# A change to a kernel

A Trainium2 kernel in raw Bass. Each change is traced through the code before it is run; then its result is given, and at the end why.

## The inputs

From the reference program:

~~~python
kernel_name = 'mk_gnn_preln_d2_gnn_r32_6c996a'
~~~

The reference program's inputs, by name, type and shape:

~~~text
x: float32 [50000, 160]
src: int32 [25000]
dst: int32 [25000]
edge_attr_16: float32 [25000, 16]
edge_attr_3: float32 [25000, 3]
edge_attr_4: float32 [25000, 4]
edge_attr_64: float32 [25000, 64]
node_vec1: float32 [50000, 1]
L0_gnn_gamma_s: float32 [64]
L0_gnn_beta_s: float32 [64]
L0_gnn_gamma_v: float32 [32]
L0_gnn_Ws_src: float32 [64, 64]
L0_gnn_Wv_src: float32 [32, 32]
L0_gnn_Ws_dst: float32 [64, 64]
L0_gnn_Wv_dst: float32 [32, 32]
L0_gnn_W_rbf: float32 [16, 224]
L0_gnn_W_alpha: float32 [96, 64]
L0_gnn_alpha_dot: float32 [1, 4, 16]
L0_gnn_Ws_val: float32 [96, 64]
L0_gnn_Wv_val: float32 [128, 32]
L0_gnn_Wg: float32 [64, 32]
L0_gnn_w2_ss: float32 [64]
L0_gnn_w2_sv: float32 [64]
L0_gnn_w2_vs: float32 [32]
L0_gnn_w2_vv0: float32 [32]
L0_gnn_w2_vv1: float32 [32]
L0_gnn_Ws_vlin: float32 [96, 64]
L0_gnn_Wv_vlin: float32 [128, 32]
L0_gnn_Wps: float32 [64, 64]
L0_gnn_Wpv: float32 [32, 32]
L1_gnn_ln1_w0: float32 [64]
L1_gnn_ln1_b0: float32 [64]
L1_gnn_ln1_w1: float32 [32]
L1_gnn_ln2_w0: float32 [64]
L1_gnn_ln2_b0: float32 [64]
L1_gnn_ln2_w1: float32 [32]
L1_gnn_msrc_ws: float32 [64, 64]
L1_gnn_msrc_wv: float32 [32, 32]
L1_gnn_mdst_ws: float32 [64, 64]
L1_gnn_mdst_bs: float32 [64]
L1_gnn_mdst_wv: float32 [32, 32]
L1_gnn_rw1: float32 [64, 64]
L1_gnn_rb1: float32 [64]
L1_gnn_rg1: float32 [64]
L1_gnn_rbe1: float32 [64]
L1_gnn_rw2: float32 [64, 64]
L1_gnn_rb2: float32 [64]
L1_gnn_rg2: float32 [64]
L1_gnn_rbe2: float32 [64]
L1_gnn_rw3: float32 [64, 224]
L1_gnn_roff: float32 [224]
L1_gnn_lin_ws: float32 [96, 128]
L1_gnn_lin_bs: float32 [128]
L1_gnn_lin_wv: float32 [128, 32]
L1_gnn_alpha_dot: float32 [8, 8]
L1_gnn_proj_ws: float32 [64, 64]
L1_gnn_proj_bs: float32 [64]
L1_gnn_proj_wv: float32 [32, 32]
L1_gnn_f1_ws: float32 [64, 192]
L1_gnn_f1_bs: float32 [192]
L1_gnn_f1_wv: float32 [32, 64]
L1_gnn_f2_ws: float32 [128, 64]
L1_gnn_f2_bs: float32 [64]
L1_gnn_f2_wv: float32 [64, 32]
~~~

## The kernel

This version passes the check below. Parts that the changes do not touch are left out, as marked.

~~~python
from contextlib import ExitStack
import numpy as np
import concourse.bass as bass
from concourse import mybir
F32 = mybir.dt.float32
I32 = mybir.dt.int32
U32 = mybir.dt.uint32
ALU = mybir.AluOpType
ACT = mybir.ActivationFunctionType
AX_X = mybir.AxisListType.X
P = 128
C0, C1 = 64, 32
CV = 3 * C1
D = C0 + CV
WN = 2 * C0 + 3 * C1
EG = 4
NG = 8
FG = 4
RING = 2
# ... lines 20 to 44 left out
class Tick:
    def __init__(self, eng, sem, step=0, per_step=0, before=0):
        self.eng, self.sem, self.step, self.per_step, self.before = eng, sem, step, per_step, before
        self.n = 0
    def mark(self, instruction):
        instruction.then_inc(self.sem, 1)
        self.n += 1
        return self.n
    def wait(self, n):
        self.eng.wait_ge(self.sem, self.step * self.per_step + (self.before + n))
    def link(self, instruction):
        self.wait(self.mark(instruction))
    def done(self):
        self.wait(self.n)
    def close(self):
        assert self.n == self.per_step, (self.n, self.per_step)
# ... lines 61 to 85 left out
def prepare(nc, io, w, flags, T):
    with ExitStack() as ctx:
        sem = lambda n: ctx.enter_context(nc.semaphore(n))
        loaded, vec, pe_done = sem("prep_loaded"), sem("prep_vec"), sem("prep_pe")
# ... lines 90 to 94 left out
        with nc.Block() as block:
            @block.sync
            def _(sp):
# ... lines 98 to 101 left out
                sp.dma_start(flags["src"][:, 0:T], io["src"]).then_inc(loaded, 16)
# ... lines 103 to 105 left out
            def _(pe):
# ... lines 107 to 112 left out
                pe.wait_ge(vec, 2)
                nc.tensor.matmul(ps[0:65, 0, 0:256], c["b0"], c["s"], start=True, stop=True).then_inc(pe_done, 1)
            @block.vector
            def _(dve):
                t = Tick(dve, vec, 0, 0)
# ... lines 118 to 150 left out
                d, src = flags["dst"], flags["src"]
                t.mark(v.memset(d[:, T:T + EG], 0))
                t.mark(v.memset(src[:, T:T + EG], 0))
                t.mark(v.memset(flags["same"][:, 0:1], 0.0))
                t.mark(v.memset(flags["nxt"][:, T - 1:T], 0.0))
                t.link(v.tensor_copy(dstf[:], d[:, 0:T]))
                t.mark(v.tensor_tensor(flags["same"][:, 1:T], dstf[:, 1:T], dstf[:, 0:T - 1], ALU.is_equal))
# ... lines 158 to 166 left out
                t.link(v.tensor_tensor(flags["row"][:, 0:T], end[:], dstf[:], ALU.add))
# ... lines 168 to 170 left out
def nodes(nc, io, w, N_STEPS):
    with ExitStack() as ctx:
        sb = lambda n, s: ctx.enter_context(nc.sbuf_tensor(n, s, F32))
        sem = lambda n: ctx.enter_context(nc.semaphore(n))
# ... lines 175 to 187 left out
        x_in = [sem("n_x_in0"), sem("n_x_in1")]
        vec, filled, fill_out = sem("n_vec"), sem("n_filled"), sem("n_fill_out")
        negm_ready, u_ready, gv_ready = sem("n_negm_ready"), sem("n_u_ready"), sem("n_gv_ready")
        r_ready, out_ready = sem("n_r_ready"), sem("n_out_ready")
        x1_out, g_out = sem("n_x1_out"), sem("n_g_out")
# ... lines 193 to 198 left out
        with nc.Block() as block:
            @block.sync
            def _(sp):
# ... lines 202 to 212 left out
                with sp.Fori(0, PAIRS - 1) as i:
# ... lines 214 to 236 left out
            def dve_step(dve, step, b, half):
                v = nc.vector
                t = Tick(dve, vec, step, STEP)
# ... lines 240 to 274 left out
            def _(act):
                with act.Fori(0, PAIRS) as i:
# ... lines 277 to 281 left out
            def _(dve):
                for j in range(NG):
                    nc.vector.tensor_copy(fill[:, j], w["l1"]["fill"]).then_inc(filled, 1)
                with dve.Fori(0, PAIRS) as i:
# ... lines 286 to 289 left out
def edges(nc, io, w, flags, T, layer, vals, logits):
    H = (4, 8)[layer]
    SW, VW = C0 // H, C1 // H
    STEPS = T // EG
# ... lines 294 to 299 left out
    with ExitStack() as ctx:
        name = lambda n: f"e{layer}_{n}"
        sb = lambda n, s, dt=F32: ctx.enter_context(nc.sbuf_tensor(name(n), s, dt))
        pb = lambda n, s: ctx.enter_context(nc.psum_tensor(name(n), s, F32))
        sem = lambda n: ctx.enter_context(nc.semaphore(name(n)))
        rows = sb("rows", [P, EG, 2, D])
        index = sb("index", [P, 2 * EG], I32)
# ... lines 307 to 309 left out
        turned = sb("turned", [P, RING, 3 * P])
        msg = sb("msg", [P, RING, D])
        prod = sb("prod", [P, RING, 352])
# ... lines 313 to 316 left out
        tp = pb("tp", [P, RING, 512])
        mm = pb("mm", [P, RING, 512])
        o1 = pb("o1", [P, RING, 512])
        if layer == 0:
            o2 = pb("o2", [P, RING, 512])
            val = sb("val", [P, EG, 224])
            val_ready, hc_ready = sem("val_ready"), sem("hc_ready")
        else:
# ... lines 325 to 336 left out
            norm_ready, h_ready, z_ready = sem("norm_ready"), sem("h_ready"), sem("z_ready")
            zt_ready, ht_ready, r_ready = sem("zt_ready"), sem("ht_ready"), sem("r_ready")
        gathered = [sem(f"gathered{j}") for j in range(EG)]
        rad_ready, pool_gate, index_ready = sem("rad_ready"), sem("pool_gate"), sem("index_ready")
        tp_ready, tp_moved, mm_ready = sem("tp_ready"), sem("tp_moved"), sem("mm_ready")
        msg_ready, prod_ready, ab_ready = sem("msg_ready"), sem("prod_ready"), sem("ab_ready")
        value_ready, kept, logit_ready = sem("value_ready"), sem("kept"), sem("logit_ready")
        vec, zeroed, gate_pe, y_ready = sem("vec"), sem("zeroed"), sem("gate_pe"), sem("y_ready")
# ... lines 345 to 349 left out
        with nc.Block() as block:
            @block.sync
            def _(sp):
                def load(g):
                    if layer == 0:
                        sp.dma_start(rad_in[:], io["attr16"][:, bass.ds(g * (EG * P), EG * P)]).then_inc(rad_ready, 16)
                    else:
                        sp.dma_start(rad_in[0:64], io["attr64"][:, bass.ds(g * (EG * P), EG * P)]).then_inc(rad_ready, 16)
# ... lines 358 to 360 left out
                with sp.Fori(0, STEPS - 1) as g:
# ... lines 362 to 367 left out
            def _(pool):
                def hold(s, value):
                    pool.wait_ge(s, value)
                    pool.sem_inc(pool_gate, 1)
                bound = pool.to_reg(io["rows"] - 1)
                with pool.Fori(0, STEPS) as g:
                    for j in range(EG):
                        hold(gathered[j], 32 * g)
                    nc.gpsimd.tensor_copy(index[:, 0:EG], flags["src"][:, bass.ds(g * EG, EG)]).then_inc(index_ready, 1)
                    nc.gpsimd.tensor_copy(index[:, EG:2 * EG], flags["dst"][:, bass.ds(g * EG, EG)]).then_inc(index_ready, 1)
                    hold(index_ready, 2 * g + 2)
                    hold(tp_ready, U * g + EG)
                    for j in range(EG):
                        for s in range(2):
                            at = index[:, s * EG + j:s * EG + j + 1].bitcast(U32)
                            nc.gpsimd.indirect_dma_start(rows[:, j, s], None, table,
                                                         bass.IndirectOffsetOnAxis(ap=at, axis=0),
                                                         bounds_check=bound).then_inc(gathered[j], 16)
            @block.tensor
            def _(pe):
                pe.sem_inc(tp_ready, TP_GRANT)
                pe.sem_inc(mm_ready, TWO)
                pe.wait_ge(zeroed, 4)
                def turn(g, u):
                    kind, j = KINDS[u // EG], u % EG
                    pe.wait_ge(tp_moved, U * g + u + 1)
                    if kind == "A":
                        if layer == 0:
                            pe.wait_ge(gathered[j], 32 * g + 32)
                        else:
                            pe.wait_ge(norm_ready, EG * g + j + 1)
                        src, cuts = rows[:, j].rearrange("p s c -> p (s c)"), (0, 128, 256, 320)
                    elif kind == "B":
                        pe.wait_ge(prod_ready, EG * g + j + 1 + TWO)
                        src, cuts = prod[:, j % RING], (0, 128, 256, 352)
                    else:
                        pe.wait_ge(val_ready, EG * g + j + 1 + TWO)
                        src, cuts = val[:, j], (0, 128, 224)
                    for c in range(len(cuts) - 1):
                        n = cuts[c + 1] - cuts[c]
                        last = nc.tensor.transpose(tp[0:n, u % RING, c * P:(c + 1) * P], src[:, cuts[c]:cuts[c + 1]], w["ident"])
                    last.then_inc(tp_ready, 1)
                def multiply(g, u):
                    kind, j, q = KINDS[u // EG], u % EG, u % RING
                    T0, T1, T2 = (turned[:, q, c * P:(c + 1) * P] for c in range(3))
                    pe.wait_ge(tp_moved, U * g + u + 1 + TWO)
                    if kind == "A":
# ... lines 415 to 419 left out
                        o = mm[:, j % RING]
# ... lines 421 to 426 left out
                    elif kind == "B":
                        pe.wait_ge(val_ready if layer == 0 else value_ready, EG * g + j + 1)
                        o = o1[:, j % RING]
# ... lines 430 to 436 left out
                    else:
                        pe.wait_ge(value_ready, EG * g + j + 1)
                        o = o2[:, j % RING]
# ... lines 440 to 442 left out
                def radial(g):
                    for n, (inp, wt) in enumerate(((rad_in, l["r1"]), (h1, l["r2"]))):
# ... lines 445 to 453 left out
                        pe.sem_inc(gate_pe, 1)
                        pe.wait_ge(ht_ready, 2 * g + n)
                        pe.sem_inc(gate_pe, 1)
# ... lines 457 to 459 left out
                with pe.Fori(0, STEPS) as g:
                    if layer == 1:
                        radial(g)
                    turn(g, 0)
                    for u in range(U):
                        if u + 1 < U:
                            turn(g, u + 1)
                        multiply(g, u)
            @block.scalar
            def _(act):
                act.sem_inc(tp_moved, TWO)
                def move(g, u):
                    n = 2 if KINDS[u // EG] == "C" else 3
                    act.wait_ge(tp_ready, U * g + u + 1 + TP_GRANT)
                    act.wait_ge(mm_ready, U * g + u + 1)
                    nc.scalar.copy(turned[:, u % RING, 0:n * P], tp[:, u % RING, 0:n * P]).then_inc(tp_moved, 1)
                def after(g, u):
                    kind, j = KINDS[u // EG], u % EG
                    act.wait_ge(mm_ready, U * g + u + 1 + TWO)
                    if kind == "A":
                        act.wait_ge(prod_ready, EG * g + j + 1)
                        nc.scalar.copy(msg[:, j % RING], mm[:, j % RING, 0:D]).then_inc(msg_ready, 1)
                    elif kind == "B":
                        o = o1[:, j % RING]
                        act.wait_ge(logit_ready, g)
                        if layer == 0:
                            act.wait_ge(tp_ready, U * g + 2 * EG + j + 1)
# ... lines 487 to 492 left out
                    else:
                        act.wait_ge(kept, g)
                        nc.scalar.activation(heads(j)[:, :, 0:SW], o2[:, j % RING, 0:C0].rearrange("p (h c) -> p h c", h=H),
# ... lines 496 to 501 left out
                with act.Fori(0, STEPS) as g:
# ... lines 503 to 505 left out
                    move(g, 0)
                    for u in range(U):
                        if u + 1 < U:
                            move(g, u + 1)
                        after(g, u)
            @block.vector
            def _(dve):
                v = nc.vector
                dve.sem_inc(prod_ready, TWO)
                dve.sem_inc(value_ready, TWO)
                if layer == 0:
                    dve.sem_inc(val_ready, TWO)
                for q in range(RING):
# ... lines 519 to 522 left out
                else:
# ... lines 524 to 527 left out
                    t = Tick(dve, vec, 0, 0)
# ... lines 529 to 570 left out
                def products(t, g, j):
                    dve.wait_ge(msg_ready, EG * g + j + 1)
                    dve.wait_ge(tp_ready, U * g + EG + j - 1 + TP_GRANT if j >= 2 else U * g + EG + j + 3)
                    dve.wait_ge(prod_ready, EG * g + j + TWO)
                    m, ww, x = msg[:, j % RING], mm[:, j % RING, D:D + WN], prod[:, j % RING]
# ... lines 576 to 642 left out
                with dve.Fori(0, STEPS) as g:
                    t = Tick(dve, vec, g, STEP, before)
                    t.link(v.tensor_copy(yg[:], y[:, bass.ds(g * EG, EG), :]))
# ... lines 646 to 652 left out
                    for j in range(EG):
                        dve.wait_ge(ab_ready, EG * g + j + 1)
                        o = o1[:, j % RING]
# ... lines 656 to 670 left out
                    v.tensor_reduce(logits[:, bass.ds(g * EG, EG), :], act_a[:].rearrange("p j (h c) -> p j h c", h=H),
                                    AX_X, ALU.add).then_inc(logit_ready, 1)
                    if layer == 0:
                        for j in range(EG):
                            dve.wait_ge(hc_ready, EG * g + j + 1)
                            dve.wait_ge(value_ready, EG * g + j + TWO)
                            o = o2[:, j % RING]
# ... lines 678 to 682 left out
                    v.tensor_copy(vals[:, bass.ds(g * EG, EG), :], value[:]).then_inc(kept, 1)
                    t.close()
def softmax(nc, w, flags, T, layer, logits):
    H = (4, 8)[layer]
    DEN_EPS = (1e-16, 1e-12)[layer]
    with ExitStack() as ctx:
        name = lambda n: f"s{layer}_{n}"
        sb = lambda n, s, dt=F32: ctx.enter_context(nc.sbuf_tensor(name(n), s, dt))
        sem = lambda n: ctx.enter_context(nc.semaphore(name(n)))
# ... lines 692 to 701 left out
        turned = ctx.enter_context(nc.psum_tensor(name("turned"), [P, 2 * H, P], F32))
        keys_t = ctx.enter_context(nc.psum_tensor(name("keys_t"), [P, 2, P], F32))
        vec, wide_ready, turned_ready = sem("vec"), sem("wide_ready"), sem("turned_ready")
        shifted, exp_ready = sem("shifted"), sem("exp_ready")
        ths = [P, T, H]
        with nc.Block() as block:
            @block.tensor
            def _(pe):
                for n in range(3):
                    pe.wait_ge(wide_ready, n + 1)
                    src, out = (keys, keys_t) if n == 0 else (wide, turned)
                    for k in range(2 if n == 0 else 2 * H):
                        last = nc.tensor.transpose(out[:, k], src[:, k], w["ident"])
                    last.then_inc(turned_ready, 1)
            @block.scalar
            def _(act):
                act.wait_ge(shifted, 1)
                nc.scalar.activation(logits[:].rearrange("p t h -> p (t h)"), fwd[:].rearrange("p t h -> p (t h)"),
                                     ACT.Exp).then_inc(exp_ready, 1)
            @block.vector
            def _(dve):
                v = nc.vector
                t = Tick(dve, vec)
                first, last, mid = flags["first"], flags["last"], flags["mid"]
                for n, key in enumerate(("head", "tail")):
                    k = v.tensor_copy(keys[:, n], flags[key][:].to_broadcast([P, P]))
                k.then_inc(wide_ready, 1)
                t.mark(v.tensor_scalar(neg_same[:], flags["same"][:], 1.0, BIG, ALU.subtract, ALU.mult))
                t.mark(v.tensor_scalar(neg_nxt[:], flags["nxt"][:], 1.0, BIG, ALU.subtract, ALU.mult))
                t.mark(v.tensor_scalar(ends[:], flags["nxt"][:], -1.0, 1.0, ALU.mult, ALU.add))
                t.mark(v.tensor_scalar(open_[:], first[:, T - 1:T], -1.0, 1.0, ALU.mult, ALU.add))
                dve.wait_ge(turned_ready, 1)
                for q, key in enumerate(("head", "tail")):
                    for n in range(2):
                        t.mark(v.tensor_scalar(eq[:, q, n], keys_t[:, n], flags[key][:], None, ALU.is_equal))
                t.done()
                t.mark(v.tensor_scalar(neg_eq[:], eq[:], 1.0, BIG, ALU.subtract, ALU.mult))
                if layer == 0:
                    t.mark(v.tensor_copy(flags["tt"][:], eq[:, 1, 1]))
                    t.link(v.tensor_tensor(work[:, 0], eq[:, 1, 1], w["low"], ALU.mult))
                    t.link(v.tensor_reduce(flags["tail_row"][:], work[:, 0], AX_X, ALU.max))
                    t.link(v.scalar_tensor_tensor(open_[:], flags["tail_row"][:], SKIP, flags["tail"][:], ALU.mult, ALU.add))
                    t.link(v.tensor_copy(flags["tail_at"][:], open_[:]))
                    t.link(v.tensor_scalar(open_[:], first[:, T - 1:T], -1.0, 1.0, ALU.mult, ALU.add))
                def across(nth, op_mask, masks, op):
                    v.tensor_copy(wide[:].rearrange("p (n h) c -> p n h c", n=2),
                                  edge[:].unsqueeze(3).to_broadcast([P, 2, H, P])).then_inc(wide_ready, 1)
                    dve.wait_ge(turned_ready, nth)
                    for q in range(2):
                        for n in range(2):
                            t.link(v.tensor_tensor(work[:], turned[:, n * H:(n + 1) * H],
                                                   masks[:, q, n].unsqueeze(1).to_broadcast([P, H, P]), op_mask))
                            t.link(v.tensor_reduce(part[:, q, n], work[:], AX_X, op))
                    t.link(v.tensor_tensor(whole[:], part[:, :, 0], part[:, :, 1], op))
                def combine():
                    bc = lambda f: f[:].unsqueeze(2).to_broadcast(ths)
                    t.link(v.tensor_tensor(total[:], total[:], bc(mid), ALU.mult))
                    for q, f in enumerate((first, last)):
                        t.link(v.tensor_tensor(fwd[:], whole[:, q].unsqueeze(1).to_broadcast(ths), bc(f), ALU.mult))
                        t.link(v.tensor_tensor(total[:], total[:], fwd[:], ALU.add))
                for h in range(H):
                    k = t.mark(v.tensor_tensor_scan(fwd[:, :, h], neg_same[:], logits[:, :, h], -BIG, ALU.add, ALU.max))
                for h in range(H):
                    t.wait(k - H + 1 + h)
                    t.mark(v.tensor_tensor_scan(total[:, ::-1, h], neg_nxt[:, ::-1], fwd[:, ::-1, h], -BIG, ALU.add, ALU.max))
                t.done()
                t.mark(v.tensor_copy(edge[:, 0], total[:, 0]))
                t.link(v.tensor_copy(edge[:, 1], total[:, T - 1]))
                across(2, ALU.add, neg_eq, ALU.max)
                combine()
                v.tensor_tensor(fwd[:], logits[:], total[:], ALU.subtract).then_inc(shifted, 1)
                dve.wait_ge(exp_ready, 1)
                for h in range(H):
                    t.mark(v.tensor_tensor_scan(fwd[:, :, h], flags["same"][:], logits[:, :, h], 0.0, ALU.mult, ALU.add))
                t.done()
                t.link(v.tensor_tensor(fwd[:], fwd[:], ends[:].unsqueeze(2).to_broadcast(ths), ALU.mult))
                for h in range(H):
                    t.mark(v.tensor_tensor_scan(total[:, ::-1, h], flags["nxt"][:, ::-1], fwd[:, ::-1, h], 0.0, ALU.mult, ALU.add))
                t.done()
                t.mark(v.tensor_scalar(edge[:, 0], total[:, 0], open_[:], None, ALU.mult))
                t.link(v.tensor_copy(edge[:, 1], total[:, T - 1]))
                across(3, ALU.mult, eq, ALU.add)
                combine()
                t.link(v.tensor_scalar(total[:], total[:], DEN_EPS, None, ALU.add))
                t.link(v.reciprocal(total[:], total[:]))
                t.link(v.tensor_tensor(logits[:], logits[:], total[:], ALU.mult))
def scatter(nc, io, w, flags, T, layer, vals, alpha):
    H = (4, 8)[layer]
    STEPS = T // EG
    l = w[("l0", "l1")[layer]]
    table = io[("x1", "agg")[layer]]
    with ExitStack() as ctx:
        name = lambda n: f"a{layer}_{n}"
        sb = lambda n, s, dt=F32: ctx.enter_context(nc.sbuf_tensor(name(n), s, dt))
# ... lines 796 to 802 stand in the diff
        turned = sb("turned", [P, RING, 2 * P])
        rows = sb("rows", [P, EG, D])
# ... lines 805 to 811 stand in the diff
            @block.gpsimd
            def _(pool):
                def hold(s, value):
                    pool.wait_ge(s, value)
# ... lines 816 to 830 stand in the diff
                                             compute_op=ALU.add).then_inc(tails_written, 16)
# ... lines 832 to 871 stand in the diff
                for q in range(RING):
                    v.memset(tp[:, q], 0.0).then_inc(zeroed, 1)
# ... lines 874 to 894 stand in the diff
def feed(nc, io, w, STEPS):
    N2 = 2 * FG
    c = w["ff"]
    FN = FG * P
    with ExitStack() as ctx:
        sb = lambda n, s, dt=F32: ctx.enter_context(nc.sbuf_tensor("f_" + n, s, dt))
        pb = lambda n, s: ctx.enter_context(nc.psum_tensor("f_" + n, s, F32))
        sem = lambda n: ctx.enter_context(nc.semaphore("f_" + n))
        x, agg, a0 = sb("x", [P, 2, N2, D]), sb("agg", [P, 2, N2, D]), sb("a0", [P, 2, N2])
        u, y = sb("u", [P, N2, D]), sb("y", [P, 2, N2, D])
        norm = sb("norm", [P, 2, N2, 161])
        res = sb("res", [P, 2, N2, D])
        stats, stat2 = sb("stats", [P, N2, 6]), sb("stat2", [P, 2, N2, 6])
        mean, var = sb("mean", [P, N2]), sb("var", [P, N2])
        mean2, var2 = sb("mean2", [P, 2, N2]), sb("var2", [P, 2, N2])
        r, r2, tmp = sb("r", [P, N2]), sb("r2", [P, 2, N2]), sb("tmp", [P, 4, 2 * N2])
        sT, vT = sb("sT", [65, FN]), sb("vT", [CV, FN])
        hid, gate = sb("hid", [P, FN]), sb("gate", [P, FN])
        f0, f1 = sb("f0", [P, FN]), sb("f1", [64, FN])
        o = sb("o", [P, FG, D])
        pS, pV = pb("pS", [65, FN]), pb("pV", [CV, FN])
        pH, pG, p0, p1 = pb("pH", [P, FN]), pb("pG", [P, FN]), pb("p0", [P, FN]), pb("p1", [64, FN])
        pO = pb("pO", [P, 2, 512])
        x_in = [sem("x_in0"), sem("x_in1")]
        vec, r_ready, y_ready, norm_ready, res_ready = sem("vec"), sem("r_ready"), sem("y_ready"), sem("norm_ready"), sem("res_ready")
        s_turned, v_turned, s_moved, v_moved = sem("s_turned"), sem("v_turned"), sem("s_moved"), sem("v_moved")
        hid_mm, fv_mm, hid_ready, gate_ready, f_ready = sem("hid_mm"), sem("fv_mm"), sem("hid_ready"), sem("gate_ready"), sem("f_ready")
        o_mm, o_ready, o_out, gate_pe = sem("o_mm"), sem("o_ready"), sem("o_out"), sem("gate_pe")
        grp = lambda a: a.rearrange("(g p j) c -> g p j c", p=P, j=N2)
        xs, aggs, outs = grp(io["x1"]), grp(io["agg"]), grp(io["out"])
        a0s = io["a0"].rearrange("(g p j) c -> g p (j c)", p=P, j=N2)
        PAIRS, EVEN = (STEPS - 1) // 2, STEPS % 2 == 0
        FRONT = N2 + MOMENTS + 1 + N2 + RSQRT + 2 * N2 + 2 * MOMENTS + 3 + RSQRT + 2
        v = nc.vector
        with nc.Block() as block:
            @block.sync
            def _(sp):
                def load(step, b, nth):
                    sp.dma_start(x[:, b], xs[step]).then_inc(x_in[b], 16)
                    sp.dma_start(agg[:, b], aggs[step]).then_inc(x_in[b], 16)
                    sp.dma_start(a0[:, b], a0s[step]).then_inc(x_in[b], 16)
                def store(step):
                    for h in range(2):
                        sp.wait_ge(o_ready, FG * (2 * step + h + 1))
                        sp.dma_start(outs[step][:, h * FG:(h + 1) * FG], o[:]).then_inc(o_out, 16)
                load(0, 0, 0)
                load(1, 1, 0)
                LOOPS = (STEPS - 2) // 2
                with sp.Fori(0, LOOPS) as i:
                    for b in range(2):
                        store(2 * i + b)
                        load(2 * i + b + 2, b, i)
                if STEPS % 2:
                    store(STEPS - 3)
                    load(STEPS - 1, 0, 0)
                    store(STEPS - 2)
                    store(STEPS - 1)
                else:
                    store(STEPS - 2)
                    store(STEPS - 1)
                sp.wait_ge(o_out, 16 * 2 * STEPS)
            @block.gpsimd
            def _(pool):
                def residual(step, b):
                    pool.wait_ge(y_ready, step + 1)
                    nc.gpsimd.tensor_tensor(res[:, b], x[:, b], y[:, b], ALU.add).then_inc(res_ready, 1)
                with pool.Fori(0, STEPS // 2) as i:
                    residual(2 * i, 0)
                    residual(2 * i + 1, 1)
                if STEPS % 2:
                    residual(STEPS - 1, 0)
            @block.vector
            def _(dve):
                def front(step, b, nth):
                    t = Tick(dve, vec, step, FRONT)
                    dve.wait_ge(norm_ready, N2 * step)
                    dve.wait_ge(x_in[b], 48 * nth + 48)
                    for j in range(N2):
                        k = t.mark(v.bn_stats(stats[:, j], x[:, b, j]))
                    t.wait(k)
# ... lines 975 to 1020 left out
                with dve.Fori(0, PAIRS) as i:
# ... lines 1022 to 1025 left out
                if EVEN:
                    front(STEPS - 1, 1, PAIRS)
                    back(STEPS - 2, 0)
                back(STEPS - 1, (STEPS - 1) % 2)
            @block.tensor
            def _(pe):
                def turn(step, b, h):
                    k = 2 * step + h
                    pe.wait_ge(norm_ready, N2 * step + (h + 1) * FG)
                    pe.sem_inc(gate_pe, 1)
                    for part, moved, rows, a, done in ((pS, s_moved, 65, 0, s_turned), (pV, v_moved, CV, 65, v_turned)):
                        pe.wait_ge(moved, k)
                        pe.sem_inc(gate_pe, 1)
                        for j in range(FG):
                            last = nc.tensor.transpose(part[:, j * P:(j + 1) * P], norm[:, b, h * FG + j, a:a + rows], w["ident"])
                        last.then_inc(done, 1)
# ... lines 1042 to 1063 left out
                turn(0, 0, 0)
                def body(step, b, more):
                    hidden(2 * step)
                    turn(step, b, 1)
                    output(2 * step)
                    hidden(2 * step + 1)
                    if more:
                        turn(step + 1, 1 - b, 0)
                    output(2 * step + 1)
                with pe.Fori(0, PAIRS) as i:
                    body(2 * i, 0, True)
                    body(2 * i + 1, 1, True)
                if EVEN:
                    body(STEPS - 2, 0, True)
                body(STEPS - 1, (STEPS - 1) % 2, False)
            @block.scalar
            def _(act):
# ... lines 1081 to 1094 left out
                HALVES = 2 * STEPS
                with act.Fori(0, HALVES - 1) as k:
# ... lines 1097 to 1099 left out
def build(nc, io, N_ROWS, T):
    with ExitStack() as ctx:
        sb = lambda n, s, dt=F32: ctx.enter_context(nc.sbuf_tensor(n, s, dt))
# ... lines 1103 to 1109 left out
        flags = {n: sb(n, [P, T + EG], I32) for n in ("src", "dst", "row")}
        flags |= {n: sb(n, [P, T]) for n in ("same", "nxt", "first", "last", "mid")}
        flags |= {n: sb(n, [P, 1]) for n in ("head", "tail", "tail_row")}
        flags["tail_at"] = sb("tail_at", [P, 1], I32)
        flags["tt"] = sb("tails_equal", [P, P])
# ... lines 1115 to 1170 left out
def kernel(**inputs):
# ... lines 1172 to 1174 left out
    N, E = a["x"].shape[0], a["src"].shape[0]
    unit = P * max(NG, 2 * FG)
    N_ROWS = -(-N // unit) * unit
    T = -(-E // (P * EG)) * EG
    E_ROWS = P * T
# ... lines 1180 to 1233 left out
    arrays = dict(
        x=padded(a["x"], N_ROWS), a0=padded(a["node_vec1"], N_ROWS),
        src=padded(a["src"], E_ROWS, N).reshape(P, T), dst=padded(a["dst"], E_ROWS, N).reshape(P, T),
# ... lines 1237 to 1249 left out
~~~

## The check

Each version is built for the chip and then run in the instruction-level simulator with its race detector on. The run must end, and the outputs must be finite and agree with the reference within bounds. A version can fail by a data race, a semaphore race, a deadlock, NaN or inf, wrong values, a read of memory that it has not written, or a refusal by the build. The simulator fills memory that was never written with NaN and refuses most reads of bytes that still belong to an earlier tile.

## Change 1, to the kernel above

~~~diff
--- before.py
+++ after.py
@@ -796,7 +796,7 @@
         pb = lambda n, s: ctx.enter_context(nc.psum_tensor(name(n), s, F32))
         sem = lambda n: ctx.enter_context(nc.semaphore(name(n)))
         weighted = sb("weighted", [P, EG, D])
-        sums = sb("sums", [P, EG + 1, D])
+        sums = sb("sums", [P, EG, D])
         merged = sb("merged", [P, D])
         same = sb("same", [P, EG])
         index = sb("index", [P, EG], I32)
@@ -805,7 +805,8 @@
         tp, out = pb("tp", [P, RING, 512]), pb("out", [P, RING, 512])
         vec, zeroed, sum_ready, tp_ready = sem("vec"), sem("zeroed"), sem("sum_ready"), sem("tp_ready")
         tp_moved, out_ready, row_ready = sem("tp_moved"), sem("out_ready"), sem("row_ready")
-        written, index_ready, pool_gate = sem("written"), sem("index_ready"), sem("pool_gate")
+        index_ready, pool_gate = sem("index_ready"), sem("pool_gate")
+        written = [sem(f"written{j}") for j in range(EG)]
         tails_ready, merged_ready, tails_written = sem("tails_ready"), sem("merged_ready"), sem("tails_written")
         tiles = EG * STEPS
         with nc.Block() as block:
@@ -816,15 +817,17 @@
                     pool.sem_inc(pool_gate, 1)
                 bound = pool.to_reg(io["rows"] - 1)
                 with pool.Fori(0, STEPS) as g:
-                    hold(written, 16 * EG * g)
-                    nc.gpsimd.tensor_copy(index[:], flags["row"][:, bass.ds(g * EG, EG)]).then_inc(index_ready, 1)
-                    hold(index_ready, g + 1)
                     for j in range(EG):
+                        hold(written[j], 16 * g)
+                        nc.gpsimd.tensor_copy(index[:, j:j + 1], flags["row"][:, bass.ds(g * EG + j, 1)]).then_inc(index_ready, 1)
+                    for j in range(EG):
+                        hold(index_ready, EG * g + j + 1)
                         hold(row_ready, EG * g + j + 1 + RING)
                         nc.gpsimd.indirect_dma_start(table, bass.IndirectOffsetOnAxis(ap=index[:, j:j + 1].bitcast(U32), axis=0),
                                                      rows[:, j], None, bounds_check=bound, oob_is_err=False,
-                                                     compute_op=ALU.add).then_inc(written, 16)
-                pool.wait_ge(written, 16 * tiles)
+                                                     compute_op=ALU.add).then_inc(written[j], 16)
+                for j in range(EG):
+                    pool.wait_ge(written[j], 16 * STEPS)
                 pool.wait_ge(row_ready, tiles + 1 + RING)
                 nc.gpsimd.indirect_dma_start(table, bass.IndirectOffsetOnAxis(ap=flags["tail_at"][:].bitcast(U32), axis=0),
                                              rows[:, 0], None, bounds_check=bound, oob_is_err=False,
@@ -832,40 +835,58 @@
                 pool.wait_ge(tails_written, 16)
             @block.tensor
             def _(pe):
-                def project(i, j, src):
+                pe.sem_inc(tp_ready, EG)
+                def turn(i, j, src):
                     pe.wait_ge(tp_moved, i + 1)
                     for c, (a, b) in enumerate(((0, 128), (128, 160))):
                         last = nc.tensor.transpose(tp[0:b - a, j % RING, c * P:(c + 1) * P], src[:, a:b], w["ident"])
                     last.then_inc(tp_ready, 1)
+                def turn_sums(g, j):
+                    pe.wait_ge(sum_ready, EG * g + j + 1)
+                    turn(EG * g + j, j, sums[:, j])
+                def project(i, j):
                     pe.wait_ge(tp_moved, i + 1 + RING)
                     pe.wait_ge(row_ready, i + 1)
                     nc.tensor.matmul(out[:, j % RING, 0:D], turned[:, j % RING, 0:P], l["p0"], start=True, stop=False)
                     nc.tensor.matmul(out[:, j % RING, 0:D], turned[0:32, j % RING, P:2 * P], l["p1"],
                                      start=False, stop=True).then_inc(out_ready, 1)
                 pe.wait_ge(zeroed, 3)
-                with pe.Fori(0, STEPS) as g:
+                turn_sums(0, 0)
+                with pe.Fori(0, STEPS - 1) as g:
                     for j in range(EG):
-                        pe.wait_ge(sum_ready, EG * g + j + 1)
-                        project(EG * g + j, j, sums[:, j + 1])
-                nc.tensor.matmul(out[:, 0, 256:256 + D], flags["tt"][:], sums[:, EG], start=True, stop=True).then_inc(tails_ready, 1)
+                        turn_sums(g + (j + 1) // EG, (j + 1) % EG)
+                        project(EG * g + j, j)
+                for j in range(EG - 1):
+                    turn_sums(STEPS - 1, j + 1)
+                    project(tiles - EG + j, j)
+                project(tiles - 1, EG - 1)
+                nc.tensor.matmul(out[:, 0, 256:256 + D], flags["tt"][:], sums[:, EG - 1], start=True, stop=True).then_inc(tails_ready, 1)
                 pe.wait_ge(merged_ready, 1)
-                project(tiles, 0, merged[:])
+                turn(tiles, 0, merged[:])
+                project(tiles, 0)
             @block.scalar
             def _(act):
                 act.sem_inc(tp_moved, RING)
                 act.sem_inc(row_ready, RING)
-                def pass_on(i, j):
-                    act.wait_ge(tp_ready, i + 1)
+                def move(i, j):
+                    act.wait_ge(tp_ready, i + 1 + EG)
                     nc.scalar.copy(turned[:, j % RING], tp[:, j % RING, 0:2 * P]).then_inc(tp_moved, 1)
+                def keep(i, j, uses):
                     act.wait_ge(out_ready, i + 1)
+                    act.wait_ge(written[j], 16 * uses)
                     nc.scalar.copy(rows[:, j], out[:, j % RING, 0:D]).then_inc(row_ready, 1)
                 act.wait_ge(zeroed, 3)
-                with act.Fori(0, STEPS) as g:
-                    act.wait_ge(written, 16 * EG * g)
+                move(0, 0)
+                with act.Fori(0, STEPS - 1) as g:
                     for j in range(EG):
-                        pass_on(EG * g + j, j)
-                act.wait_ge(written, 16 * tiles)
-                pass_on(tiles, 0)
+                        move(EG * g + j + 1, j + 1)
+                        keep(EG * g + j, j, g)
+                for j in range(EG):
+                    if j < EG - 1:
+                        move(tiles - EG + j + 1, j + 1)
+                    keep(tiles - EG + j, j, STEPS - 1)
+                move(tiles, 0)
+                keep(tiles, 0, STEPS)
             @block.vector
             def _(dve):
                 v = nc.vector
@@ -874,21 +895,20 @@
                 v.memset(sums[:], 0.0).then_inc(zeroed, 1)
                 dve.wait_ge(zeroed, 3)
                 with dve.Fori(0, STEPS) as g:
-                    t = Tick(dve, vec, g, 3)
+                    t = Tick(dve, vec, g, 2)
                     dve.wait_ge(sum_ready, EG * g)
                     step = bass.ds(g * EG, EG)
                     t.mark(v.tensor_copy(same[:], flags["same"][:, step]))
                     t.mark(v.tensor_tensor(weighted[:].rearrange("p j (h c) -> p j h c", h=H),
                                            vals[:, step, :].rearrange("p j (h c) -> p j h c", h=H),
                                            alpha[:, step, :].unsqueeze(3).to_broadcast([P, EG, H, D // H]), ALU.mult))
-                    t.mark(v.tensor_copy(sums[:, 0], sums[:, EG]))
                     t.done()
                     t.close()
-                    dve.wait_ge(tp_ready, EG * g)
                     for j in range(EG):
                         if j:
                             dve.wait_ge(sum_ready, EG * g + j)
-                        v.scalar_tensor_tensor(sums[:, j + 1], sums[:, j], same[:, j:j + 1], weighted[:, j],
+                        dve.wait_ge(tp_ready, EG * g + j + 1)
+                        v.scalar_tensor_tensor(sums[:, j], sums[:, (j - 1) % EG], same[:, j:j + 1], weighted[:, j],
                                                ALU.mult, ALU.add).then_inc(sum_ready, 1)
                 dve.wait_ge(tails_ready, 1)
                 v.tensor_copy(merged[:], out[:, 0, 256:256 + D]).then_inc(merged_ready, 1)
~~~

### Trace

1. The hunks in order, all in `scatter`.
   - `sums` shrinks from 5 to 4 column blocks.
   - The semaphore `written` becomes four semaphores, `written0` to `written3`.
   - Pool: the index copy is split per column, each behind `hold(written[j], 16 * g)`. `index_ready` counts 4 per step, and each DMA increments `written[j]`. The final wait covers all four.
   - PE: `tp_ready` receives a grant of 4, and `project` is split into `turn` and `project`. The transpose of tile i+1 now precedes the product of tile i. The tails matmul reads `sums[:, EG - 1]`.
   - ACT: `pass_on` is split into `move` and `keep`, and `move(i+1)` precedes `keep(i)`.
   - DVE: the carry copy is gone, the Tick counts 2, `tp_ready` is waited per j, and the carry comes from `sums[:, (j - 1) % EG]`.

2. `sums`: four blocks are unchanged in size and one is removed, so space falls. `weighted`, `same` and `rows` keep their shapes. Three more semaphores in one scope stay below the 256 on the core, of which some are reserved, on the printed lines.

3. Does DVE read the right carry? At g=0, j=0 it reads `sums[:, 3]`, which `v.memset(sums[:], 0.0)` wrote behind `wait_ge(zeroed, 3)`. At j=1 it reads block 0 after `sum_ready` >= 1. At g=1, j=0 it reads block 3 after `dve.wait_ge(sum_ready, EG * g)` = 4. The last j=3 writes block 3 after `sum_ready` >= 4g+3, so the j=0 read of block 3 has completed. Values and order agree with the old carry.

4. Can DVE overwrite a block that PE still transposes? The wait is `tp_ready` >= 4g+j+1, with 4 granted. At g=0 the grant meets all four waits. At g=1, j=0 it needs 5, which is one transpose done: tile 0, the reader of block 0. At g=1, j=3 it needs 8, so tile 3. Closed by that per-j wait. `same` and `weighted` are rewritten only after `sum_ready` >= 4g, when every reader is done. The Tick marks two and closes at 2.

5. PE transposes: `turn(i)` waits `tp_moved` >= i+1. With the grant of 2, moves up to i-2 are done, and i-2 used the same `tp` slot. ACT `move(i)` waits `tp_ready` >= i+1+4, which is i+1 transposes. Tile 0 needs 5, tile 1 needs 6. These counts match the grant.

6. `turned`: `move(i+1)` writes the slot that `project(i-1)` read. ACT has passed `keep(i-1)`, whose `act.wait_ge(out_ready, i + 1)` means `project(i-1)` completed. For i=1, `move(2)` follows `keep(0)`, which needed `out_ready` >= 1. Product i waits `tp_moved` >= i+3, hence move i. No hole here.

7. Trip counts: PE turns tile 0, then in the loop tiles 1 to tiles-4, then tiles-3 to tiles-1, then tiles. The products are 0 to tiles-5, then tiles-4 to tiles-2, then tiles-1, then tiles. ACT moves 0, then 1 to tiles-4, then tiles-3 to tiles-1, then tiles. Its keeps run 0 to tiles-1, then tiles. Both sides agree. `move(..., 4)` uses `4 % RING` = 0, the right slot.

8. Deadlock: PE at tile i needs sum i+1, move i and keep i-2. ACT needs transpose i+1 before keep i, and PE issues that transpose before product i. DVE needs only the transpose one step back. Pool's DMAs need keeps, and keep i needs `written[j]` from the previous step. At g=0 every `written` wait is for 0. There is no cycle.

9. Pool index and rows: column j is rewritten after `written[j]` >= 16g, the previous DMA that read it. DMA j waits `index_ready` >= 4g+j+1 and `row_ready` >= 4g+j+3, that is keep 4g+j. ACT rewrites `rows[:, j]` after `written[j]` >= 16g. Only one DMA is in flight per semaphore, so 16 means landed. The tail `keep(tiles, 0, STEPS)` waits `written[0]`.

10. Do accumulating DMAs of different steps now overlap on one table row? Step g+1 waits for all four of step g through the first loop's four holds before any DMA is issued, so the old order between steps survives. Within a step the four are unordered, on row values made by lines partly left out. The change does not widen this.

11. `out` banks: each slot is 512 fp32, one bank. Product i waits `row_ready` >= i+1, with 2 granted, so keeps up to i-2 are done. Same-slot reuse is guarded for every ordinary tile.

12. The tails matmul writes `out[:, 0, 256:256 + D]`, bank 0, with no wait of its own. The last ordinary tile in bank 0 is tiles-2 (j=2), read by `keep(tiles-2)`. Which wait on PE covers that read? `project(tiles-1)` waited `row_ready` >= tiles, so keeps to tiles-3 only. It also waited `tp_moved` >= tiles+2, so `move(tiles-1)`.

13. In the old ACT order `pass_on(tiles-2)` kept tile tiles-2 before copying tile tiles-1, so that `tp_moved` wait implied the keep on ScalarE's strict FIFO. Now the tail runs `move(tiles-1)` and then `keep(tiles-2)`. The move's increment says nothing of the keep, and `sum_ready` comes from DVE. With STEPS=10: project(39) needs 40 on `row_ready`, so keep 37. Keep 38 may still be waiting on `written[2]` >= 144 or be reading bank 0 columns 0 to 159.

14. Is that harmful with disjoint columns? The Trainium skill's PSUM page says that a TensorE write and a ScalarE read in one bank and quadrant collide even at disjoint columns, and that guarding must go by bank. All partitions are used here. The DVE read `v.tensor_copy(merged[:], out[:, 0, 256:256 + D])` is ordered only behind `tails_ready`, so it too can meet keep 38 in bank 0.

15. Later accesses: `project(tiles)` waits `row_ready` >= tiles+1, so keep tiles-1 and with it keep tiles-2. `merged_ready` covers the DVE read. The gap is only at the tails matmul and the merged copy.

16. Weighing: values, counts and memory close everywhere. One fault remains, an unordered PSUM bank access at the end of each scatter, opened by swapping move and keep. Actual overlap depends on timing, and columns are disjoint, so a checker working only by bytes could let it through. The forecast is a data race reported as a PSUM bank conflict.

Verdict before the run: it fails with a data race (chance of passing: 32 in 100).

### Result

The version failed with a data race.

~~~text
PsumBankConflict: PSUM bank conflict (core 0): Activation READ(a0_out) and the earlier PE WRITE(a0_out) both use PSUM bank 2, partitions 0-31, and nothing orders them: the earlier instruction is PE instruction #4339 and engine Activation is only synchronized with PE instructions through #4336.
Prior Instruction I-2005 :  PE Matmult out=[dt.float32@a0_out_set+256:[[1024, 128], [1, 160]]] in=[dt.float32@a0_sums_set+480:[[640, 128], [1, 160]], dt.float32@tails_equal_set:[[128, 128], [1, 128]]] start_tensor_calc=True stop_tensor_calc=True tile_size=(128, 128) tile_position=(0, 0)  update:S[a0_tails_ready]++1
Current Instruction I-2082 : ACT TensorCopy wait:S[a0_written2]>=768 out=[dt.float32@a0_rows_set+320:[[640, 128], [1, 160]]] in=[dt.float32@a0_out_set:[[1024, 128], [1, 160]]]  update:S[a0_row_ready]++1
~~~

## Trying a fix

Step 12 found this fault. `I-2005` is the tails matmul; `I-2082`, with `written2` >= 768 = 16 * 48, is the keep of tile 194 of 196. PE needs `row_ready` >= 197: the grant of 2 plus keeps 0 to 194. `tails_ready` then covers the DVE read too.

~~~diff
--- before.py
+++ after.py
@@ -861,4 +861,5 @@
                     project(tiles - EG + j, j)
                 project(tiles - 1, EG - 1)
+                pe.wait_ge(row_ready, tiles - 1 + RING)
                 nc.tensor.matmul(out[:, 0, 256:256 + D], flags["tt"][:], sums[:, EG - 1], start=True, stop=True).then_inc(tails_ready, 1)
                 pe.wait_ge(merged_ready, 1)
~~~

Keep tiles-2 is now finished before PE writes bank slot 0 again, and the later keep tiles-1 uses slot 1. No cycle appears: both keeps depend on products already issued and on earlier DMAs, not on `tails_ready`. The only uncounted increment, keep tiles-1, follows the counted ones on ScalarE. Memory and counts stay as they were. The remaining risk is a fault in the second `scatter` or in the end checks that this stop hid. Chance of passing: 90 in 100.

The patched version passed the check.

The run confirms that the one wait orders the bank accesses; it was not run on a chip. The patch cures the fault and gives up only the overlap of the tails matmul, and of what waits for it, with that keep. Putting `keep` of tile tiles-2 before `move` of tile tiles-1 on ACT would also order the read, as the old code did; this was not run. "The only uncounted increment, keep tiles-1" is false: `keep(tiles, 0, STEPS)` also increments `row_ready`, safely, since it comes after the wait.

## Why change 1 failed

The deciding rule is on the Trainium skill's page on PSUM: guard by bank and quadrant, since a TensorE write and a ScalarE read collide even at disjoint columns. Before the change, `pass_on` kept each tile before it copied the next one, so the `tp_moved` wait covered the read. A chip is exposed to an error and wrong data if the two overlap in time.

The trace in hindsight. The forecast was right, and steps 12 and 13 decided it. The result settles the doubt in step 16 about a checker working by bytes: this one reports the bank.

Step 15 is false in "hence keep tiles-1". `row_ready` >= tiles+1, less the grant of 2, is tiles-1 keeps, so up to keep tiles-2, which is still the one that reads bank 0.

Step 14 also named the DVE copy into `merged` against the same keep. The patched version orders that pair as well, since the copy waits for `tails_ready`, which now follows the keep. The clause in step 10 on row values rests on left-out lines.

To carry over. When a copy into one buffer is moved ahead of a PSUM read on the same engine, recount which wait still covers that read for every later access by another engine to the same bank and quadrant, one-off matmuls after the loop and at other columns included.
